# A change to a kernel

A Trainium2 kernel in raw Bass. Each change is traced through the code before it is run; then its result is given, and at the end why.

## The inputs

From the reference program:

~~~python
kernel_name = 'mk_lm_tower_d1_tok_ids2048_r4_52a10f'
~~~

The reference program's inputs, by name, type and shape:

~~~text
x: int32 [8, 256]
L0_tok_embed_low: float32 [50257, 64]
L0_tok_project_up: float32 [512, 64]
L0_attn_W_in: float32 [1536, 512]
L0_attn_b_in: float32 [1536]
L0_attn_W_out: float32 [512, 512]
L0_attn_b_out: float32 [512]
L0_ffn_gate_cp: float32 [8134]
L0_ffn_up_cp: float32 [8134]
L0_ffn_down_cp: float32 [8134]
~~~

## The kernel

This version passes the check below. Parts that the changes do not touch are left out, as marked.

~~~python
# ... lines 1 to 6 stand in the diff
F32 = mybir.dt.float32
F32R = mybir.dt.float32r
U32 = mybir.dt.uint32
U8 = mybir.dt.uint8
ALU = mybir.AluOpType
ACT = mybir.ActivationFunctionType
AX = mybir.AxisListType
P = 128
HID = 512
INTER = 2048
BATCH, SEQ = 8, 256
TOKENS = BATCH * SEQ
RANK = 64
HEADS, HEAD_DIM = 16, 32
EPS = 1e-5
SCALE = float(HEAD_DIM) ** -0.5
MASKED = -1e30
BLOCK_TILES = 4
BLOCK = BLOCK_TILES * P
STEPS = TOKENS // BLOCK
TILES = TOKENS // P
KT = HID // P
MT = INTER // P
BLOCK_SEQS = BLOCK // SEQ
SEQ_TILES = SEQ // P
QUAD = P // HEAD_DIM
GROUPS_A = KT * BLOCK_SEQS
N_WEIGHTS = HID * INTER
N_CTRL = max(16, int(N_WEIGHTS / 128.9))
DEG = 4
# ... lines 37 to 42 left out
FEAT = 32
STACK = 3 * FEAT
U_SCALE = 64.0
GM = MT // GROUPS
# ... lines 47 to 69 left out
def _tables():
    interval, step = _grid()
    rows = interval.reshape(INTER, HID)
    first = rows[:, 0]
    ends = np.array([[np.searchsorted(r, r[0] + 1 + c) for c in range(WINDOWS)] for r in rows])
# ... lines 75 to 78 left out
    group = [[] for _ in range(GROUPS)]
# ... lines 80 to 88 left out
    spare = where >= HID
    where = np.where(spare, (where - HID + 1) * PITCH - 1, where)
    psi = np.zeros((4, INTER, SEGS, DEG))
    phi = np.zeros((5, INTER, WINDOWS))
    for n, i in enumerate(order):
# ... lines 94 to 97 left out
        for c in range(WINDOWS):
            h = start[g, c] + WIN
            if h < HID and rows[i, h] == first[i] + c:
# ... lines 101 to 104 left out
    for g in range(GROUPS):
        for t in range(KT):
            for r in range(P):
                h = where[t, r]
                if t == g and not spare[t, r]:
# ... lines 110 to 118 left out
    for g in range(GROUPS):
        for r in range(P):
            if spare[g, r]:
# ... lines 122 to 126 left out
            n = slice(g * INTER // GROUPS, (g + 1) * INTER // GROUPS)
            side[r, n] = rows[order[n], h] - first[order[n]] - c
# ... lines 129 to 135 left out
    low = np.floor(np.arange(INTER) * step).astype(np.int64)
    kind = low[tile].reshape(GROUPS, GM, P)
    d_starts = [min(int(kind[:, r].min()), D_SEGS - D_WIDE) for r in range(GM)]
    assert all(kind[:, r].max() + 1 < d_starts[r] + D_WIDE for r in range(GM))
    for m in range(MT):
        for r in range(P):
            i = tile[m, r]
            for x in range(2):
                k = low[i] + x
                at = DEG * (k - d_starts[m % GM])
                d_eval[at:at + DEG, m, x, r] = ((i - PITCH * k) / D_SCALE) ** np.arange(DEG)
            d_side[r, m] = interval.reshape(HID, INTER)[:, i] - d_first - low[i]
# ... lines 148 to 152 left out
    f32 = {
        "c_psi": by_partition(psi, 1), "c_phi": by_partition(phi, 1), "c_dpsi": by_partition(d_psi, 1),
        "c_mask": np.tile(causal, (1, QUAD)), "c_ident": np.eye(P),
# ... lines 156 to 162 left out
def _windows(points, starts, width, tiles):
    padded = np.concatenate([points[:1], points, np.repeat(points[-1:], D_WIN)])
    rows = np.stack([padded[s:s + width] for s in starts])
    return np.ascontiguousarray(rows.reshape(tiles, P, width).transpose(1, 0, 2).reshape(P, -1))
def build(nc, a, out, d_starts):
    with ExitStack() as top:
        banks = top.enter_context(nc.psum_tensor("banks", [P, 8, 512], F32))
        bank = [banks[:, n, :] for n in range(8)]
# ... lines 171 to 176 left out
        with ExitStack() as ctx:
            attention(nc, a, ctx, sems, banks, bank, h_all, ident, splines, norm2)
        with ExitStack() as ctx:
            ffn(nc, a, out, ctx, sems, bank, h_all, ident, splines, norm2)
# ... lines 181 to 187 left out
def apart(engine, tick):
    engine.sem_inc(tick, 1)
def attention(nc, a, ctx, sems, banks, bank, h_all, ident, splines, norm2):
    def sb(name, shape, dt=F32, where=ctx):
        return where.enter_context(nc.sbuf_tensor(name, shape, dt))
# ... lines 193 to 204 left out
    bias_qk = sb("bias_qk", [P, 2 * KT])
    bias_v = sb("bias_v", [P, KT])
    bias_out = sb("bias_out", [P, HID])
    mask = sb("mask", [P, QUAD * P], F32R)
# ... lines 209 to 211 left out
    with ExitStack() as prep:
# ... lines 213 to 215 left out
        mask_f = sb("mask_f", [P, QUAD * P], where=prep)
        parts = [(up_f[:, :], up_hi[:, :])] + [(win_f[:, k, :], win_hi[:, k, :]) for k in range(KT)] \
# ... lines 218 to 223 left out
        def _(sp):
# ... lines 225 to 234 left out
            sp.dma_start(bias_qk[:, :], a["b_qk"]).then_inc(const_in, 16)
# ... lines 236 to 239 left out
        def _(pool):
            pool.wait_ge(tok_in, 16)
            for n in range(TILES):
                pool.indirect_dma_start(
                    out=low_all[:, n, :], out_offset=None, in_=a["embed"],
# ... lines 245 to 247 left out
        def _(act):
            for n, (src, hi) in enumerate(parts):
                act.wait_ge(loaded, 16 * (2 + 2 * KT))
                act.activation(hi, src, ACT.Copy).then_inc(split_hi, 1)
# ... lines 252 to 255 left out
        def _(dve):
            for n, (src, hi, lo) in enumerate(rests):
                dve.wait_ge(split_hi, n + 1)
                dve.tensor_tensor(lo, src, hi.bitcast(F32), ALU.subtract).then_inc(split_lo, 1)
# ... lines 260 to 262 left out
    q_hi = sb("q_hi", [P, 2, BLOCK], F32R)
    q_lo = sb("q_lo", [P, 2, BLOCK], F32R)
    k_hi = sb("k_hi", [P, BLOCK_TILES, QUAD, P], F32R)
    k_lo = sb("k_lo", [P, BLOCK_TILES, QUAD, P], F32R)
    v = sb("v", [P, BLOCK_TILES, HID])
    p = sb("p", [P, 2, 3, QUAD, P])
# ... lines 269 to 271 left out
    row_max = sb("row_max", [P, 2, 2, QUAD])
    neg_max = sb("neg_max", [P, 2, 2, QUAD])
    sums = sb("sums", [P, 2, 2, QUAD])
    recips = sb("recips", [P, 2, 2, QUAD])
    stats = sb("stats", [P, BLOCK_TILES, 6])
    mean_var = sb("mean_var", [P, BLOCK_TILES, 2])
    var_eps = sb("var_eps", [P, BLOCK_TILES])
# ... lines 279 to 288 stand in the diff
    turn_bank = [bank[3], bank[4]]
# ... lines 290 to 303 stand in the diff
        pe.matmul(psum_out, hi_t, hi, start=first, stop=False)
# ... lines 305 to 315 stand in the diff
            pe.wait_ge(low2_ready, i + 1)
            for t in range(BLOCK_TILES):
                mm = pe.transpose(spare[:, t * P:(t + 1) * P], low2[:, t, :, :].rearrange("p a r -> p (a r)"),
                                  ident[:, :])
            mm.then_inc(low_mm, 1)
        def embed(i, t):
            if t == 0:
                pe.wait_ge(low_ready, i + 1)
            else:
                pe.wait_ge(h_copied, i * BLOCK_TILES + t)
            tk = slice(t * P, (t + 1) * P)
            pe.matmul(spare[:, :], low_t[:, tk], up_hi[:, :], start=True, stop=False)
            pe.matmul(spare[:, :], low_t[0:RANK, tk], up_lo[:, :], start=False, stop=True).then_inc(h_mm, 1)
        def turn_tokens(i, k):
            if k == 0:
                pe.wait_ge(x_ready, i * BLOCK_TILES + BLOCK_TILES)
            elif not first_step(i):
                pe.wait_ge(xt_done, i * KT + k)
            for t in range(BLOCK_TILES):
# ... lines 335 to 361 stand in the diff
                o = score_banks[:, n, :]
                tq = slice(sq * SEQ + q * P, sq * SEQ + (q + 1) * P)
                if q == k:
                    pe.matmul(o, ident_r[:, :], mask[:, :], start=True, stop=False)
                tk = sq * SEQ_TILES + k
                mm = split3(pe, o, q_hi[:, m % 2, tq], q_lo[:, m % 2, tq],
                            k_hi[:, tk, :, :].rearrange("p h k -> p (h k)"),
                            k_lo[:, tk, :, :].rearrange("p h k -> p (h k)"), q != k, True)
                if n != 1:
                    mm.then_inc(sc_mm, 1)
        def turn(i, g):
            pe.wait_ge(p_normal, i * GROUPS_A + g + 1)
            for n in range(3):
# ... lines 375 to 377 left out
                for hd in range(QUAD):
                    mm = pe.transpose(turn_bank[c % 2][:, hd * P:(hd + 1) * P], p[:, g % 2, n, hd, :], ident[:, :])
                mm.then_inc(pt_mm, 1)
        def values(i, g):
            m, sq = divmod(g, BLOCK_SEQS)
            cols = slice(m * P, (m + 1) * P)
            pe.wait_ge(pt_done, i * 3 * GROUPS_A + 3 * g + 3)
# ... lines 385 to 391 stand in the diff
            mm.then_inc(pv_mm, 1)
        def project_out(i, t):
            if t == 0:
                pe.wait_ge(p_ready, i * GROUPS_A + GROUPS_A)
            if t % SEQ_TILES == 0:
                pe.wait_ge(at_done, i * GROUPS_A + GROUPS_A - BLOCK_SEQS + t // SEQ_TILES + 1)
            tk = slice(t * P, (t + 1) * P)
            for k in range(KT):
                mm = split3(pe, out_bank[t][:, :], at_hi[:, k, tk], at_lo[:, k, tk],
                            wout_hi[:, k, :], wout_lo[:, k, :], k == 0, k == KT - 1)
# ... lines 402 to 446 stand in the diff
                pe.wait_ge(out_done, i * BLOCK_TILES + 2)
                scores(nxt, 0)
            project_out(i, 2)
            project_out(i, 3)
        low_turn(0)
        for t in range(BLOCK_TILES):
# ... lines 453 to 467 stand in the diff
    def _(act):
        def low(i):
            act.wait_ge(low_mm, i + 1)
            act.activation(low_t[:, :], spare[:, :], ACT.Copy).then_inc(low_hi, 1)
        def embedded(i, t):
            act.wait_ge(h_mm, i * BLOCK_TILES + t + 1)
            act.activation(x[:, t, :], spare[:, :], ACT.Copy).then_inc(h_copied, 1)
# ... lines 475 to 491 stand in the diff
                for q in range(SEQ_TILES):
                    blocks = slice(q, 2 * q + 1)
                    e = act.activation(p[:, g % 2, blocks, hd, :], score_banks[:, blocks, hd * P:(hd + 1) * P],
                                       ACT.Exp, bias=neg_max[:, g % 2, q, hd:hd + 1], scale=SCALE,
                                       accum_out=sums[:, g % 2, q, hd:hd + 1])
            e.then_inc(p_ready, 1)
        def attended(i, g):
            m, sq = divmod(g, BLOCK_SEQS)
            act.wait_ge(pv_mm, i * GROUPS_A + g + 1)
            for r in range(QUAD):
                rows = slice(r * HEAD_DIM, (r + 1) * HEAD_DIM)
                act.activation(by_tile(at_hi[rows, m, sq * SEQ:(sq + 1) * SEQ]), o_banks[rows, :, r * P:(r + 1) * P],
# ... lines 504 to 530 stand in the diff
        for t in range(BLOCK_TILES):
# ... lines 532 to 539 stand in the diff
        step(STEPS - 1, False)
# ... lines 541 to 548 stand in the diff
        def inverse_deviation(i):
            pool.wait_ge(stat_ready, i + 1)
            apart(pool, pool_tick)
            pool.tensor_scalar(var_eps[:, :], mean_var[:, :, 1], EPS, None, ALU.add).then_inc(pool_a, 1)
            pool.wait_ge(pool_a, i + 1)
            pool.tensor_tensor(rstd[:, :], var_eps[:, :], minus_half[:, :], ALU.pow).then_inc(rstd_ready, 1)
        def step(i, more):
            for g in range(GROUPS_A):
                pool.wait_ge(recip_ready, i * GROUPS_A + g + 1)
                for n in range(3):
                    part = p[:, g % 2, n, :, :]
                    ins = pool.tensor_tensor(part, part, recips[:, g % 2, min(n, 1), :].unsqueeze(2)
# ... lines 561 to 573 stand in the diff
            step(i, True)
        step(STEPS - 1, False)
        splines.coefficients(pool)
        norm2.rstd_of(pool, 0)
    @block.vector
    def _(dve):
        def look_up(i):
            dve.tensor_copy(low2[:, :, :, :], low_all[:, bass.ds(i * BLOCK_TILES, BLOCK_TILES), :].unsqueeze(2)
                            .broadcast_to([P, BLOCK_TILES, 2, RANK])).then_inc(low2_ready, 1)
        def low(i):
# ... lines 584 to 593 stand in the diff
                st = dve.bn_aggr(mean_var[:, t, :], stats[:, t, :])
            st.then_inc(stat_ready, 1)
        def normalise(i):
            dve.wait_ge(rstd_ready, i + 1)
            for t in range(BLOCK_TILES):
                dve.wait_ge(h_kept, i * BLOCK_TILES + t + 1)
                dve.tensor_scalar(x[:, t, :], x[:, t, :], mean_var[:, t, 0:1], rstd[:, t:t + 1], ALU.subtract,
                                  ALU.mult).then_inc(x_ready, 1)
        def tokens_lo(i, k):
# ... lines 603 to 628 stand in the diff
                src = score_banks[:, q:2 * q + 1, :].rearrange("p b (h k) -> p h b k", h=QUAD)
                dve.tensor_reduce(row_max[:, g % 2, q, :], src, AX.XY, ALU.max).then_inc(max_read, 1)
            dve.wait_ge(max_read, i * 2 * GROUPS_A + 2 * g + 2)
            dve.tensor_scalar(neg_max[:, g % 2, :, :], row_max[:, g % 2, :, :], -SCALE, None,
                              ALU.mult).then_inc(max_ready, 1)
        def over_sums(i, g):
            dve.wait_ge(p_ready, i * GROUPS_A + g + 1)
            dve.reciprocal(recips[:, g % 2, :, :], sums[:, g % 2, :, :]).then_inc(recip_ready, 1)
        def turned(i, g):
            for n in range(3):
                c = 3 * g + n
                dve.wait_ge(pt_mm, i * 3 * GROUPS_A + c + 1)
                dve.tensor_copy(pt[:, g % 2, n, :], turn_bank[c % 2][:, :]).then_inc(pt_done, 1)
        def attended(i, g):
            m, sq = divmod(g, BLOCK_SEQS)
            for r in range(QUAD):
                rows = slice(r * HEAD_DIM, (r + 1) * HEAD_DIM)
                own = slice(sq * SEQ, (sq + 1) * SEQ)
                dve.wait_ge(at_hi_done, (i * GROUPS_A + g) * QUAD + r + 1)
                ins = dve.scalar_tensor_tensor(
                    out=by_tile(at_lo[rows, m, own]), in0=o_banks[rows, :, r * P:(r + 1) * P],
                    scalar=bias_v[rows, m:m + 1], in1=by_tile(at_hi[rows, m, own]).bitcast(F32),
                    op0=ALU.add, op1=ALU.subtract)
            ins.then_inc(at_done, 1)
        def add_out(i, t):
            dve.wait_ge(out_mm, i * BLOCK_TILES + t + 1)
            row = h_all[:, bass.ds(i * BLOCK_TILES + t, 1), :].rearrange("p a n -> p (a n)")
            dve.tensor_tensor(row, out_bank[t][:, :], row, ALU.add).then_inc(out_done, 1)
        def step(i, more):
# ... lines 658 to 696 stand in the diff
                maxima(nxt, 0)
            add_out(i, 2)
            add_out(i, 3)
# ... lines 700 to 711 stand in the diff
            step(i, True)
        step(STEPS - 1, False)
    @block.sync
    def _(sp):
        sp.wait_ge(proj_done, STEPS * JOBS)
# ... lines 717 to 722 left out
def flat(t):
    names = " ".join("abcd"[:len(t.shape) - 1])
    return t[(slice(None),) * len(t.shape)].rearrange(f"p {names} -> p ({names})")
def weighted(engine, link, term, dst, points_of, table_of, taps, shape):
    t = term[:, 0:int(np.prod(shape))].rearrange("p (a b c) -> p a b c", a=shape[0], b=shape[1])
    link(engine.tensor_tensor(dst, points_of(0), table_of(0), ALU.mult))
# ... lines 729 to 734 stand in the diff
    stats = sb("stats2", [P, BLOCK_TILES, 6])
    mean_var = sb("mean_var2", [P, BLOCK_TILES, 2])
    var_eps = sb("var_eps2", [P, BLOCK_TILES])
    minus_half = sb("minus_half2", [P, BLOCK_TILES])
    rstd = sb("rstd2", [P, BLOCK_TILES])
    stat_ready, rstd_ready, x_ready, dve_a, pool_a, dve_tick, pool_tick = sems(
        "stat_ready2", "rstd_ready2", "x_ready2", "dve_a2", "pool_a2", "dve_tick2", "pool_tick2")
    def h_row(i, t):
        return h_all[:, bass.ds(i * BLOCK_TILES + t, 1), :].rearrange("p a n -> p (a n)")
    def moments_of(dve, i):
        for t in range(BLOCK_TILES):
            dve.bn_stats(stats[:, t, :], h_row(i, t)).then_inc(dve_a, 1)
        for t in range(BLOCK_TILES):
            dve.wait_ge(dve_a, i * BLOCK_TILES + t + 1)
            apart(dve, dve_tick)
            ins = dve.bn_aggr(mean_var[:, t, :], stats[:, t, :])
        ins.then_inc(stat_ready, 1)
    def normalise(dve, i, x):
# ... lines 753 to 755 left out
        for t in range(BLOCK_TILES):
            row = h_row(i, t)
# ... lines 758 to 767 left out
            for dst, src in pieces:
                ins = dve.tensor_scalar(dst, src, mean_var[:, t, 0:1], rstd[:, t:t + 1], ALU.subtract, ALU.mult)
            ins.then_inc(x_ready, 1)
    def rstd_of(pool, i):
        if first_step(i):
            pool.memset(minus_half[:, :], -0.5)
        pool.wait_ge(stat_ready, i + 1)
        apart(pool, pool_tick)
# ... lines 776 to 782 stand in the diff
        self.size = 0
        with ExitStack() as ctx:
            def sb(name, shape, dt=F32):
                self.size += 4 * int(np.prod(shape[1:]))
                return ctx.enter_context(nc.sbuf_tensor(name, shape, dt))
            def twice(name, shape):
                loaded = raw(nc, name + "_in", shape)
                return loaded, sb(name, shape, F32R)
            self.d_side = sb("d_side", [P, MT, HID // 4], U32)
            self.psi = sb("psi", [P, 4, MT, SEGS, DEG])
            self.phi = sb("phi", [P, 5, MT, WINDOWS])
            self.points = {w: sb(f"{w}_points", [P, MT, G_WIN]) for w in NAMES}
            self.d_eval_in, self.d_eval = twice("d_eval", [STACK, MT, 2, P])
            self.d_psi = sb("d_psi", [P, 4, KT, D_SEGS, DEG])
            assert 4 * 4 * INTER <= self.size
            self.d_points = sb("d_points", [P, KT, D_WIN])
            self.d_coef = sb("d_coef", [P, KT, D_SEGS * DEG])
            self.term = sb("term", [P, MT * MOM])
            self.coef = {w: sb(f"{w}_coef", [P, MT, FEAT]) for w in NAMES}
            assert 4 * (4 * INTER + BLOCK_TILES * HID) <= self.size
            self.evaluate_in, self.evaluate = twice("evaluate", [STACK, GROUPS, 2, P])
            self.side = sb("side", [P, INTER // 4], U32)
            self.d_thrice = sb("d_thrice", [P, GM, KT, 3, FEAT])
            self.d_stack = sb("d_stack", [STACK, GM, HID], F32R)
        self.a, self.d_starts = a, d_starts
        self.table_in, self.eval_in, self.matrices_ready, self.d_coef_done, self.d_laid_out, self.coef_done, self.link = sems(
            "table_in", "eval_in", "matrices_ready", "d_coef_done", "d_laid_out", "coef_done", "gen_a")
# ... lines 810 to 819 left out
    def as_parts(self, act):
        act.wait_ge(self.eval_in, 16 * 4)
        for src, dst in ((self.evaluate_in, self.evaluate), (self.d_eval_in, self.d_eval)):
            act.activation(flat(dst), flat(src), ACT.Copy).then_inc(self.matrices_ready, 1)
        act.wait_ge(self.d_coef_done, 1)
        for r, first in enumerate(self.d_starts):
            act.activation(self.d_thrice[:, r, :, :, :], self.d_coef[:, :, DEG * first:DEG * first + FEAT]
                           .unsqueeze(2).broadcast_to([P, KT, 3, FEAT]), ACT.Copy).then_inc(self.d_laid_out, 1)
    def coefficients(self, pool):
# ... lines 829 to 833 left out
        pool.sem_inc(self.d_coef_done, 1)
# ... lines 835 to 842 left out
        pool.sem_inc(self.coef_done, 1)
def ffn(nc, a, out, ctx, sems, bank, h_all, ident, splines, norm2):
    def sb(name, shape, dt=F32, where=ctx):
        return where.enter_context(nc.sbuf_tensor(name, shape, dt))
# ... lines 847 to 861 left out
    (xt_mm, xt_hi_done, xt_done, feat_mm, feat_hi, feat_done, gu_mm, silu_done, prod_done, act_hi_done, act_done,
# ... lines 863 to 865 left out
    h_row, x_ready = norm2.h_row, norm2.x_ready
    LN_AT, BASIS_AT = 9, 14
    with ExitStack() as gen:
# ... lines 869 to 875 left out
        for w in NAMES:
            for g in range(GROUPS):
                n = slice(g * INTER // GROUPS, (g + 1) * INTER // GROUPS)
# ... lines 879 to 881 left out
        def schedule(turn, job):
            for t in range(GM):
                turn(t)
            for j in range(len(jobs)):
                if j % 2 == 0 and GM + j // 2 < len(turns):
                    turn(GM + j // 2)
                job(j)
        def rest_done(j):
            return (lo_vector, j // 3 + 1) if j % 3 == 2 else (lo_pool, j + 1 - (j + 1) // 3)
        def rest(engine, j):
            engine.wait_ge(hi_done, j + 1)
            engine.tensor_tensor(jobs[j][5], w_f[:, j % W_BUFS, :], jobs[j][4].bitcast(F32),
                                 ALU.subtract).then_inc(rest_done(j)[0], 1)
        block = gen.enter_context(nc.Block())
        @block.sync
        def _(sp):
# ... lines 898 to 900 left out
        def _(pe):
            def turn(t):
# ... lines 903 to 908 left out
                for n, rows in enumerate(turns[t][0]):
                    mm = pe.transpose(bank[t % 2][0:STACK, n * P:(n + 1) * P],
                                      rows.rearrange("p c f -> p (c f)"), ident[:, :])
                mm.then_inc(turn_mm, 1)
            def job(j):
                t, coefs, matrices = jobs[j][0:3]
                pe.wait_ge(far_lo, t + 1)
                if j >= 3:
                    pe.wait_ge(picked, j - 2)
                for x in range(2):
                    mm = pe.matmul(bank[2 + 2 * (j % 3) + x][:, :], matrices[:, x, :], coefs, start=True, stop=True)
                mm.then_inc(evaluated, 1)
            pe.wait_ge(splines.matrices_ready, 2)
            schedule(turn, job)
        @block.scalar
        def _(act):
            def turn(t):
                act.wait_ge(turn_mm, t + 1)
                act.activation(turns[t][1], bank[t % 2][0:STACK, :], ACT.Copy).then_inc(far_hi, 1)
# ... lines 928 to 932 left out
            def job(j):
                act.wait_ge(evaluated, j + 1)
                if j >= W_BUFS:
                    act.wait_ge(*rest_done(j - W_BUFS))
                act.activation(w_f[:, j % W_BUFS, :], bank[2 + 2 * (j % 3)][:, :], ACT.Copy).then_inc(copied, 1)
                if j > 0:
                    copy_hi(j - 1)
                if j == LN_AT - 2:
                    act.wait_ge(turn_mm, GM + GROUPS)
                    lay_out("up")
# ... lines 943 to 946 left out
            schedule(turn, job)
            copy_hi(len(jobs) - 1)
        @block.vector
        def _(dve):
            def turn(t):
                low = slice(2 * FEAT, STACK)
                dve.wait_ge(far_hi, t + 1)
                dve.tensor_tensor(turns[t][1][low, :], bank[t % 2][low, :], turns[t][1][low, :].bitcast(F32),
                                  ALU.subtract).then_inc(far_lo, 1)
            def job(j):
                dve.wait_ge(copied, j + 1)
                dve.copy_predicated(w_f[:, j % W_BUFS, :], jobs[j][3],
                                    bank[3 + 2 * (j % 3)][:, :]).then_inc(picked, 1)
                if j > 0 and (j - 1) % 3 == 2:
                    rest(dve, j - 1)
                if j == LN_AT:
                    dve.wait_ge(laid_out, len(NAMES))
                    norm2.normalise(dve, 0, x)
                if j == BASIS_AT:
                    dve.wait_ge(basis_in, 32)
                    for src, dst in ((basis_hi_in, basis_hi), (basis_lo_in, basis_lo)):
                        dve.tensor_copy(flat(dst), flat(src))
            dve.wait_ge(splines.eval_in, 16 * 4)
            schedule(turn, job)
            rest(dve, len(jobs) - 1)
        @block.gpsimd
        def _(pool):
# ... lines 974 to 979 left out
    acc = bank[0:4]
    front = bank[4:8]
    block = ctx.enter_context(nc.Block())
    @block.tensor
    def _(pe):
        def turn(i, g):
            for t in range(BLOCK_TILES):
                mm = pe.transpose(front[g][:, t * P:(t + 1) * P], x[:, t, g * P:(g + 1) * P], ident[:, :])
            mm.then_inc(xt_mm, 1)
        def step(i, more):
            pe.wait_ge(xt_done, i * KT + KT)
            for g in range(GROUPS):
                for k in range(KT):
                    for n, (w, y) in enumerate(((basis_hi, xt_hi), (basis_hi, xt_lo), (basis_lo, xt_hi))):
# ... lines 994 to 996 left out
            def gate_up(m):
# ... lines 998 to 1004 left out
                cols = slice(m * P, (m + 1) * P)
                for n, w in enumerate(NAMES):
                    o = front[2 * (m % 2) + n][:, :]
                    pe.matmul(o, near_hi[w][:, cols], xt_hi[:, g, :], start=True, stop=False)
                    pe.matmul(o, near_lo[w][:, cols], xt_hi[:, g, :], start=False, stop=False)
                    pe.matmul(o, near_hi[w][:, cols], xt_lo[:, g, :], start=False, stop=False)
                    mm = pe.matmul(o, far[w][:, cols], feat[:, g, :], start=False, stop=True)
                mm.then_inc(gu_mm, 1)
            def down(m):
                pe.wait_ge(act_done, i * MT + m + 1)
                for t in range(BLOCK_TILES):
                    tk = slice(t * P, (t + 1) * P)
# ... lines 1017 to 1019 left out
                    pe.matmul(acc[t][:, :], act_hi[:, m % 2, tk], down_hi[:, m, :], start=first, stop=False)
                    pe.matmul(acc[t][:, :], act_lo[:, m % 2, tk], down_hi[:, m, :], start=False, stop=False)
                    mm = pe.matmul(acc[t][:, :], act_hi[:, m % 2, tk], down_lo[:, m, :], start=False, stop=last)
                mm.then_inc(down_mm, 1)
            for m in range(MT + 2):
                if m < MT:
                    gate_up(m)
                elif more:
                    n = m - MT
                    if n == 0:
                        pe.wait_ge(x_ready, (i + 1) * BLOCK_TILES + BLOCK_TILES)
# ... lines 1031 to 1035 left out
        pe.wait_ge(x_ready, BLOCK_TILES)
# ... lines 1037 to 1043 left out
    def _(act):
        def turned(i, g):
            act.wait_ge(xt_mm, i * KT + g + 1)
            act.activation(xt_hi[:, g, :], front[g][:, :], ACT.Copy).then_inc(xt_hi_done, 1)
# ... lines 1048 to 1074 left out
    def _(pool):
        with pool.Fori(1, STEPS) as i:
            norm2.rstd_of(pool, i)
    @block.vector
    def _(dve):
        def turned(i, g):
            dve.wait_ge(xt_hi_done, i * KT + g + 1)
            dve.tensor_tensor(xt_lo[:, g, :], front[g][:, :], xt_hi[:, g, :].bitcast(F32),
                              ALU.subtract).then_inc(xt_done, 1)
        def step(i, more):
            for g in range(GROUPS):
                mid = slice(FEAT, 2 * FEAT)
                dve.wait_ge(feat_hi, i * GROUPS + g + 1)
                dve.tensor_tensor(feat[mid, g, :], front[g][mid, :], feat[mid, g, :].bitcast(F32),
                                  ALU.subtract).then_inc(feat_done, 1)
            def split_lo(m):
                dve.wait_ge(act_hi_done, i * MT + m + 1)
                dve.tensor_tensor(act_lo[:, m % 2, :], act_f[:, m % 2, :], act_hi[:, m % 2, :].bitcast(F32),
                                  ALU.subtract).then_inc(act_done, 1)
            for m in range(MT):
# ... lines 1095 to 1099 left out
                if more and m == MT // 2:
                    norm2.moments_of(dve, i + 1)
                if more and m == MT // 2 + 3:
                    norm2.normalise(dve, i + 1, x)
# ... lines 1104 to 1108 left out
            for t in range(BLOCK_TILES):
                dve.tensor_tensor(h_row(i, t), acc[t][:, :], h_row(i, t), ALU.add).then_inc(out_ready, 1)
# ... lines 1111 to 1117 left out
    def _(sp):
        rows = out.rearrange("b s d -> (b s) d")
        with sp.Fori(0, STEPS) as i:
            for t in range(BLOCK_TILES):
                sp.wait_ge(out_ready, i * BLOCK_TILES + t + 1)
                sp.dma_start(rows[bass.ds(i * BLOCK + t * P, P), :], h_row(i, t)).then_inc(stored, 16)
        sp.wait_ge(stored, 16 * TILES)
def kernel(x, L0_tok_embed_low, L0_tok_project_up, L0_attn_W_in, L0_attn_b_in, L0_attn_W_out, L0_attn_b_out,
           L0_ffn_gate_cp, L0_ffn_up_cp, L0_ffn_down_cp):
    import concourse.bacc as bacc
# ... lines 1128 to 1149 left out
~~~

## The check

Each version is built for the chip and then run in the instruction-level simulator with its race detector on. The run must end, and the outputs must be finite and agree with the reference within bounds. A version can fail by a data race, a semaphore race, a deadlock, NaN or inf, wrong values, a read of memory that it has not written, or a refusal by the build. The simulator fills memory that was never written with NaN and refuses most reads of bytes that still belong to an earlier tile.

## Change 1, to the kernel above

~~~diff
--- before.py
+++ after.py
@@ -1,6 +1,5 @@
 from contextlib import ExitStack
 from math import comb
-from types import SimpleNamespace
 import numpy as np
 import concourse.bass as bass
 from concourse import mybir
@@ -279,10 +278,10 @@
     minus_half = sb("minus_half", [P, BLOCK_TILES])
     rstd = sb("rstd", [P, BLOCK_TILES])
     (low2_ready, low_mm, low_hi, low_ready, h_mm, h_copied, h_kept, stat_ready, rstd_ready, x_ready, xt_mm, xt_hi_done,
-     xt_done, proj_mm, proj_hi, proj_done, sc_mm, max_read, max_ready, p_ready, recip_ready, p_normal, pt_mm,
+     xt_done, proj_mm, proj_hi, proj_done, k_ready, sc_mm, max_read, max_ready, p_ready, recip_ready, p_normal, pt_mm,
      pt_done, pv_mm, at_hi_done, at_done, out_mm, out_done, keys_clear, dve_a, pool_a, dve_tick, pool_tick) = sems(
         "low2_ready", "low_mm", "low_hi", "low_ready", "h_mm", "h_copied", "h_kept", "stat_ready", "rstd_ready",
-        "x_ready", "xt_mm", "xt_hi_done", "xt_done", "proj_mm", "proj_hi", "proj_done", "sc_mm", "max_read",
+        "x_ready", "xt_mm", "xt_hi_done", "xt_done", "proj_mm", "proj_hi", "proj_done", "k_ready", "sc_mm", "max_read",
         "max_ready", "p_ready", "recip_ready", "p_normal", "pt_mm", "pt_done", "pv_mm", "at_hi_done",
         "at_done", "out_mm", "out_done", "keys_clear", "dve_a", "pool_a", "dve_tick", "pool_tick")
     score_banks = banks[:, 0:3, :]
@@ -290,14 +289,13 @@
     o_banks = banks[:, 5:7, :]
     spare = bank[7]
     out_bank = [bank[0], bank[1], bank[3], bank[4]]
-    FIRST_JOBS = BLOCK_TILES + 2
-    JOBS = BLOCK_TILES + 2 * KT
+    ORDER = (("q", 0, bank[7]), ("k", 0, bank[7]), ("v", 0, bank[5]), ("v", 1, bank[6]), ("q", 1, bank[7]),
+             ("k", 1, bank[7]), ("v", 2, bank[5]), ("v", 3, bank[6]), ("q", 2, bank[7]), ("k", 2, bank[7]),
+             ("q", 3, bank[7]), ("k", 3, bank[7]))
+    JOBS = len(ORDER)
+    PLACE = {(what, n): j for j, (what, n, _) in enumerate(ORDER)}
+    WITH_GROUP = [PLACE[("q", 1)], PLACE[("k", 1)], PLACE[("q", 2)], PLACE[("k", 2)], PLACE[("q", 3)], PLACE[("k", 3)]]
     BLOCKS = ((0, 0), (1, 0), (1, 1))
-    def job(j):
-        if 2 <= j < FIRST_JOBS:
-            return j - 2, None, None, bank[(7, 5, 6, 5)[j - 2]]
-        m, is_k = divmod(j if j < 2 else j - BLOCK_TILES, 2)
-        return None, m, is_k, spare
     def xt_bank(i, k):
         return bank[k] if first_step(i) else spare
     def split3(pe, psum_out, hi_t, lo_t, hi, lo, first, last):
@@ -305,11 +303,9 @@
         pe.matmul(psum_out, lo_t, hi, start=False, stop=False)
         return pe.matmul(psum_out, hi_t, lo, start=False, stop=last)
     block = ctx.enter_context(nc.Block())
-    HIS = KT * (1 + QUAD)
+    HIS = KT * (1 + 2 * QUAD)
     LN_AT = 4
     XT_AT = 6
-    def copies(m, is_k):
-        return m * (1 + QUAD) + 1 + is_k * QUAD
     @block.tensor
     def _(pe):
         def low_turn(i):
@@ -335,27 +331,27 @@
                 mm = pe.transpose(xt_bank(i, k)[:, t * P:(t + 1) * P], x[:, t, k * P:(k + 1) * P], ident[:, :])
             mm.then_inc(xt_mm, 1)
         def project(i, j):
-            t, m, is_k, o = job(j)
+            what, m, o = ORDER[j]
             if j == 0:
                 pe.wait_ge(xt_done, i * KT + KT)
-            if j == 1 or j >= FIRST_JOBS:
-                pe.wait_ge(proj_done, i * JOBS + j)
-            if j == 5:
-                pe.wait_ge(proj_done, i * JOBS + 4)
             for k in range(KT):
-                if t is not None:
-                    tk, cols = slice(t * P, (t + 1) * P), slice(2 * HID, 3 * HID)
+                if what == "v":
+                    tk, cols = slice(m * P, (m + 1) * P), slice(2 * HID, 3 * HID)
                     mm = split3(pe, o[:, :], xt_hi[:, k, tk], xt_lo[:, k, tk],
                                 win_hi[:, k, cols], win_lo[:, k, cols], k == 0, k == KT - 1)
                 else:
-                    cols = slice(is_k * HID + m * P, is_k * HID + (m + 1) * P)
+                    at = (what == "k") * HID + m * P
+                    cols = slice(at, at + P)
                     mm = split3(pe, o[:, :], win_hi[:, k, cols], win_lo[:, k, cols],
                                 xt_hi[:, k, :], xt_lo[:, k, :], k == 0, k == KT - 1)
             mm.then_inc(proj_mm, 1)
+        def tile_read(i, what, n):
+            pe.wait_ge(proj_done, i * JOBS + PLACE[(what, n)] + 1)
         def scores(i, g):
             m, sq = divmod(g, BLOCK_SEQS)
             if sq == 0:
-                pe.wait_ge(proj_done, i * JOBS + (FIRST_JOBS + 2 * m if m else 2))
+                tile_read(i, "q", m)
+            pe.wait_ge(k_ready, (i * KT + m) * BLOCK_SEQS + sq + 1)
             if g > 0:
                 pe.wait_ge(p_ready, i * GROUPS_A + g)
             for n, (q, k) in enumerate(BLOCKS):
@@ -385,7 +381,7 @@
             if g > 0:
                 pe.wait_ge(at_done, i * GROUPS_A + g)
             else:
-                pe.wait_ge(proj_done, i * JOBS + FIRST_JOBS)
+                tile_read(i, "v", BLOCK_TILES - 1)
             for n, (q, k) in enumerate(BLOCKS):
                 mm = pe.matmul(o_banks[:, q, :], v[:, sq * SEQ_TILES + k, cols], pt[:, g % 2, n, :],
                                start=k == 0, stop=q == k)
@@ -402,45 +398,57 @@
             mm.then_inc(out_mm, 1)
         def step(i, more):
             nxt = i + 1
-            for j in range(2, FIRST_JOBS):
-                project(i, j)
             for g in range(GROUPS_A):
-                if g > 0:
+                if g == 0:
+                    project(i, PLACE[("v", 0)])
+                    if more:
+                        tile_read(i, "k", 0)
+                        low_turn(nxt)
+                    project(i, PLACE[("v", 1)])
+                    if more:
+                        pe.wait_ge(low_ready, nxt + 1)
+                    else:
+                        tile_read(i, "k", 0)
+                    project(i, PLACE[("q", 1)])
+                else:
                     scores(i, g)
-                if g < JOBS - FIRST_JOBS:
-                    if more and g == 1:
-                        pe.wait_ge(low_ready, nxt + 1)
-                    if more and 2 <= g <= 4:
-                        pe.wait_ge(h_copied, nxt * BLOCK_TILES + (1, 3, 4)[g - 2])
-                    project(i, FIRST_JOBS + g)
+                    if g < len(WITH_GROUP):
+                        before = ORDER[WITH_GROUP[g] - (3 if g == 2 else 1)]
+                        tile_read(i, before[0], before[1])
+                        if more and g % 2 == 1:
+                            pe.wait_ge(h_copied, nxt * BLOCK_TILES + (1, 3, 4)[g // 2])
+                        project(i, WITH_GROUP[g])
                 if g == 1 and not first_step(i):
                     pe.wait_ge(out_done, i * BLOCK_TILES)
                 if g >= 1:
                     turn(i, g - 1)
-                if more and g == 2:
-                    pe.wait_ge(proj_done, i * JOBS + FIRST_JOBS + g + 1)
-                    embed(nxt, 1)
+                if g == 1:
+                    tile_read(i, "v", 1)
+                    project(i, PLACE[("v", 2)])
+                    project(i, PLACE[("v", 3)])
+                if more and g in (2, 4):
+                    tile_read(i, "q", 1 + g // 2)
+                    embed(nxt, 1 if g == 2 else 3)
                 if more and g >= XT_AT:
                     if g == XT_AT:
-                        pe.wait_ge(proj_done, i * JOBS + JOBS)
+                        tile_read(i, "k", KT - 1)
                     turn_tokens(nxt, 2 * (g - XT_AT))
                 if g >= 2:
                     values(i, g - 2)
-                if more and g in (0, 1, 3):
-                    pe.wait_ge(proj_done, i * JOBS + FIRST_JOBS + g + 1)
-                if more and g == 0:
-                    low_turn(nxt)
-                if more and 1 <= g <= 3:
-                    embed(nxt, (0, 2, 3)[g - 1])
+                if more and g in (0, 2):
+                    if g == 0:
+                        tile_read(i, "q", 1)
+                    embed(nxt, g)
                 if more and g >= XT_AT:
                     turn_tokens(nxt, 2 * (g - XT_AT) + 1)
-            if more:
-                project(nxt, 0)
             values(i, GROUPS_A - 2)
             if more:
-                project(nxt, 1)
+                project(nxt, PLACE[("q", 0)])
             turn(i, GROUPS_A - 1)
             project_out(i, 0)
+            if more:
+                tile_read(nxt, "q", 0)
+                project(nxt, PLACE[("k", 0)])
             project_out(i, 1)
             values(i, GROUPS_A - 1)
             if more:
@@ -453,15 +461,18 @@
             embed(0, t)
         for k in range(KT):
             turn_tokens(0, k)
-        project(0, 0)
-        project(0, 1)
+        project(0, PLACE[("q", 0)])
+        tile_read(0, "q", 0)
+        project(0, PLACE[("k", 0)])
         scores(0, 0)
         step(0, True)
         with pe.Fori(1, STEPS - 1) as i:
             step(i, True)
         step(STEPS - 1, False)
-    def head_keys(t, r):
-        return t[r * HEAD_DIM:(r + 1) * HEAD_DIM, :, r, :]
+    def head_keys(t, r, sq):
+        return t[r * HEAD_DIM:(r + 1) * HEAD_DIM, sq * SEQ_TILES:(sq + 1) * SEQ_TILES, r, :]
+    def copies(m, sq, r):
+        return m * (1 + 2 * QUAD) + 1 + sq * QUAD + r + 1
     def by_tile(ap):
         return ap.rearrange("p (t k) -> p t k", k=P)
     @block.scalar
@@ -475,17 +486,18 @@
         def tokens_hi(i, k):
             act.wait_ge(xt_mm, i * KT + k + 1)
             act.activation(xt_hi[:, k, :], xt_bank(i, k)[:, :], ACT.Copy).then_inc(xt_hi_done, 1)
-        def projected(i, j):
-            _, m, is_k, src = job(j)
+        def queries(i, m):
+            j = PLACE[("q", m)]
             act.wait_ge(proj_mm, i * JOBS + j + 1)
-            b = bias_qk[:, is_k * KT + m:is_k * KT + m + 1]
-            if not is_k:
-                act.activation(q_hi[:, m % 2, :], src[:, :], ACT.Identity, bias=b).then_inc(proj_hi, 1)
-            else:
-                for r in range(QUAD):
-                    rows = slice(r * HEAD_DIM, (r + 1) * HEAD_DIM)
-                    act.activation(head_keys(k_hi, r), by_tile(src[rows, :]), ACT.Identity,
-                                   bias=b[rows, :]).then_inc(proj_hi, 1)
+            act.activation(q_hi[:, m % 2, :], ORDER[j][2][:, :], ACT.Identity,
+                           bias=bias_qk[:, m:m + 1]).then_inc(proj_hi, 1)
+        def keys(i, m, sq):
+            j = PLACE[("k", m)]
+            act.wait_ge(proj_mm, i * JOBS + j + 1)
+            for r in range(QUAD):
+                rows = slice(r * HEAD_DIM, (r + 1) * HEAD_DIM)
+                act.activation(head_keys(k_hi, r, sq), by_tile(ORDER[j][2][rows, sq * SEQ:(sq + 1) * SEQ]),
+                               ACT.Identity, bias=bias_qk[rows, KT + m:KT + m + 1]).then_inc(proj_hi, 1)
         def exponentials(i, g):
             act.wait_ge(max_ready, i * GROUPS_A + g + 1)
             for hd in range(QUAD):
@@ -504,27 +516,32 @@
                                ACT.Identity, bias=bias_v[rows, m:m + 1]).then_inc(at_hi_done, 1)
         def step(i, more):
             nxt = i + 1
+            if more:
+                low(nxt)
             for g in range(GROUPS_A):
                 exponentials(i, g)
-                if g < JOBS - FIRST_JOBS:
-                    projected(i, FIRST_JOBS + g)
-                if more and g == 2:
-                    embedded(nxt, 1)
+                if g < len(WITH_GROUP):
+                    if g % 2 == 0:
+                        queries(i, 1 + g // 2)
+                    else:
+                        keys(i, 1 + g // 2, 0)
+                if more and g in (2, 4):
+                    embedded(nxt, 1 if g == 2 else 3)
                 if more and g >= XT_AT:
                     tokens_hi(nxt, 2 * (g - XT_AT))
                 if g >= 2:
                     attended(i, g - 2)
-                if more and g == 0:
-                    low(nxt)
-                if more and 1 <= g <= 3:
-                    embedded(nxt, (0, 2, 3)[g - 1])
+                if g < len(WITH_GROUP) and g % 2 == 1:
+                    keys(i, 1 + g // 2, 1)
+                if more and g in (0, 2):
+                    embedded(nxt, g)
                 if more and g >= XT_AT:
                     tokens_hi(nxt, 2 * (g - XT_AT) + 1)
-            if more:
-                projected(nxt, 0)
             attended(i, GROUPS_A - 2)
             if more:
-                projected(nxt, 1)
+                queries(nxt, 0)
+                keys(nxt, 0, 0)
+                keys(nxt, 0, 1)
             attended(i, GROUPS_A - 1)
         act.wait_ge(keys_clear, 2)
         low(0)
@@ -532,8 +549,9 @@
             embedded(0, t)
         for k in range(KT):
             tokens_hi(0, k)
-        projected(0, 0)
-        projected(0, 1)
+        queries(0, 0)
+        keys(0, 0, 0)
+        keys(0, 0, 1)
         step(0, True)
         with act.Fori(1, STEPS - 1) as i:
             step(i, True)
@@ -541,8 +559,8 @@
         splines.as_parts(act)
     @block.gpsimd
     def _(pool):
-        def keep(i):
-            for t in range(BLOCK_TILES):
+        def keep(i, tiles):
+            for t in tiles:
                 pool.wait_ge(h_copied, i * BLOCK_TILES + t + 1)
                 pool.tensor_tensor(h_all[:, bass.ds(i * BLOCK_TILES + t, 1), :].rearrange("p a n -> p (a n)"),
                                    x[:, t, :], bias_out[:, :], ALU.add).then_inc(h_kept, 1)
@@ -561,13 +579,14 @@
                                              .broadcast_to([P, QUAD, P]), ALU.mult)
                 ins.then_inc(p_normal, 1)
                 if more and g == LN_AT - 1:
-                    keep(i + 1)
+                    keep(i + 1, range(BLOCK_TILES - 1))
                 if more and g == LN_AT:
                     inverse_deviation(i + 1)
+                    keep(i + 1, range(BLOCK_TILES - 1, BLOCK_TILES))
         pool.memset(minus_half[:, :], -0.5)
         pool.memset(k_hi[:, :, :, :].rearrange("p a b c -> p (a b c)").bitcast(F32), 0.0).then_inc(keys_clear, 1)
         pool.memset(k_lo[:, :, :, :].rearrange("p a b c -> p (a b c)").bitcast(F32), 0.0).then_inc(keys_clear, 1)
-        keep(0)
+        keep(0, range(BLOCK_TILES))
         inverse_deviation(0)
         step(0, True)
         with pool.Fori(1, STEPS - 1) as i:
@@ -584,10 +603,10 @@
             dve.wait_ge(low_hi, i + 1)
             dve.tensor_tensor(low_t[RANK:, :], spare[RANK:, :], low_t[RANK:, :].bitcast(F32),
                               ALU.subtract).then_inc(low_ready, 1)
+        def moment_of(i, t):
+            dve.wait_ge(h_copied, i * BLOCK_TILES + t + 1)
+            dve.bn_stats(stats[:, t, :], x[:, t, :]).then_inc(dve_a, 1)
         def moments_of(i):
-            for t in range(BLOCK_TILES):
-                dve.wait_ge(h_copied, i * BLOCK_TILES + t + 1)
-                dve.bn_stats(stats[:, t, :], x[:, t, :]).then_inc(dve_a, 1)
             for t in range(BLOCK_TILES):
                 dve.wait_ge(dve_a, i * BLOCK_TILES + t + 1)
                 apart(dve, dve_tick)
@@ -603,26 +622,26 @@
             dve.wait_ge(xt_hi_done, i * KT + k + 1)
             dve.tensor_tensor(xt_lo[:, k, :], xt_bank(i, k)[:, :], xt_hi[:, k, :].bitcast(F32),
                               ALU.subtract).then_inc(xt_done, 1)
-        def projected(i, j):
-            t, m, is_k, src = job(j)
-            if t is not None:
-                dve.wait_ge(proj_mm, i * JOBS + j + 1)
-                dve.tensor_copy(v[:, t, :], src[:, :]).then_inc(proj_done, 1)
-                return
-            b = bias_qk[:, is_k * KT + m:is_k * KT + m + 1]
-            if not is_k:
-                dve.wait_ge(proj_hi, i * HIS + copies(m, is_k))
-                dve.scalar_tensor_tensor(out=q_lo[:, m % 2, :], in0=src[:, :], scalar=b,
-                                         in1=q_hi[:, m % 2, :].bitcast(F32), op0=ALU.add,
-                                         op1=ALU.subtract).then_inc(proj_done, 1)
-            else:
-                for r in range(QUAD):
-                    rows = slice(r * HEAD_DIM, (r + 1) * HEAD_DIM)
-                    dve.wait_ge(proj_hi, i * HIS + copies(m, is_k) - QUAD + r + 1)
-                    ins = dve.scalar_tensor_tensor(
-                        out=head_keys(k_lo, r), in0=by_tile(src[rows, :]), scalar=b[rows, :],
-                        in1=head_keys(k_hi, r).bitcast(F32), op0=ALU.add, op1=ALU.subtract)
-                ins.then_inc(proj_done, 1)
+        def v_tile(i, t):
+            j = PLACE[("v", t)]
+            dve.wait_ge(proj_mm, i * JOBS + j + 1)
+            dve.tensor_copy(v[:, t, :], ORDER[j][2][:, :]).then_inc(proj_done, 1)
+        def queries(i, m):
+            dve.wait_ge(proj_hi, i * HIS + m * (1 + 2 * QUAD) + 1)
+            dve.scalar_tensor_tensor(out=q_lo[:, m % 2, :], in0=ORDER[PLACE[("q", m)]][2][:, :],
+                                     scalar=bias_qk[:, m:m + 1], in1=q_hi[:, m % 2, :].bitcast(F32), op0=ALU.add,
+                                     op1=ALU.subtract).then_inc(proj_done, 1)
+        def keys(i, m, sq):
+            for r in range(QUAD):
+                rows = slice(r * HEAD_DIM, (r + 1) * HEAD_DIM)
+                dve.wait_ge(proj_hi, i * HIS + copies(m, sq, r))
+                ins = dve.scalar_tensor_tensor(
+                    out=head_keys(k_lo, r, sq), in0=by_tile(ORDER[PLACE[("k", m)]][2][rows, sq * SEQ:(sq + 1) * SEQ]),
+                    scalar=bias_qk[rows, KT + m:KT + m + 1], in1=head_keys(k_hi, r, sq).bitcast(F32), op0=ALU.add,
+                    op1=ALU.subtract)
+            ins.then_inc(k_ready, 1)
+            if sq == BLOCK_SEQS - 1:
+                dve.sem_inc(proj_done, 1)
         def maxima(i, g):
             for q in range(SEQ_TILES):
                 dve.wait_ge(sc_mm, i * 2 * GROUPS_A + 2 * g + q + 1)
@@ -658,39 +677,47 @@
             nxt = i + 1
             if more:
                 look_up(nxt)
-            for j in range(2, FIRST_JOBS):
-                projected(i, j)
-                if j == 2:
-                    over_sums(i, 0)
+            v_tile(i, 0)
+            if more:
+                low(nxt)
+            v_tile(i, 1)
             for g in range(GROUPS_A):
                 if g > 0:
                     maxima(i, g)
                     turned(i, g - 1)
+                if g < len(WITH_GROUP):
+                    if g % 2 == 0:
+                        queries(i, 1 + g // 2)
+                    else:
+                        keys(i, 1 + g // 2, 0)
+                if more and g >= XT_AT:
+                    tokens_lo(nxt, 2 * (g - XT_AT))
+                over_sums(i, g)
+                if g >= 2:
+                    attended(i, g - 2)
+                if g < len(WITH_GROUP) and g % 2 == 1:
+                    keys(i, 1 + g // 2, 1)
+                if g == 1:
+                    v_tile(i, 2)
+                    v_tile(i, 3)
+                if more and 1 <= g <= LN_AT:
+                    moment_of(nxt, g - 1)
                 if more and g == LN_AT:
                     moments_of(nxt)
-                if g < JOBS - FIRST_JOBS:
-                    projected(i, FIRST_JOBS + g)
-                if more and g >= XT_AT:
-                    tokens_lo(nxt, 2 * (g - XT_AT))
-                if g > 0:
-                    over_sums(i, g)
-                if g >= 2:
-                    attended(i, g - 2)
-                if more and g == 0:
-                    low(nxt)
                 if more and g == LN_AT + 1:
                     normalise(nxt)
                 if more and g >= XT_AT:
                     tokens_lo(nxt, 2 * (g - XT_AT) + 1)
-            if more:
-                projected(nxt, 0)
             attended(i, GROUPS_A - 2)
             if more:
-                projected(nxt, 1)
+                queries(nxt, 0)
             turned(i, GROUPS_A - 1)
             if not more:
                 norm2.moments_of(dve, 0)
             add_out(i, 0)
+            if more:
+                keys(nxt, 0, 0)
+                keys(nxt, 0, 1)
             add_out(i, 1)
             attended(i, GROUPS_A - 1)
             if more:
@@ -700,12 +727,15 @@
         dve.wait_ge(keys_clear, 2)
         look_up(0)
         low(0)
+        for t in range(BLOCK_TILES):
+            moment_of(0, t)
         moments_of(0)
         normalise(0)
         for k in range(KT):
             tokens_lo(0, k)
-        projected(0, 0)
-        projected(0, 1)
+        queries(0, 0)
+        keys(0, 0, 0)
+        keys(0, 0, 1)
         maxima(0, 0)
         step(0, True)
         with dve.Fori(1, STEPS - 1) as i:
@@ -729,6 +759,9 @@
     for m in range(1, taps):
         link(engine.tensor_tensor(t, points_of(m), table_of(m), ALU.mult))
         link(engine.tensor_tensor(dst, dst, t, ALU.add))
+class Parts:
+    def __init__(self, **parts):
+        self.__dict__.update(parts)
 def second_norm(nc, ctx, sems, h_all):
     def sb(name, shape):
         return ctx.enter_context(nc.sbuf_tensor(name, shape, F32))
@@ -776,7 +809,7 @@
         pool.tensor_scalar(var_eps[:, :], mean_var[:, :, 1], EPS, None, ALU.add).then_inc(pool_a, 1)
         pool.wait_ge(pool_a, i + 1)
         pool.tensor_tensor(rstd[:, :], var_eps[:, :], minus_half[:, :], ALU.pow).then_inc(rstd_ready, 1)
-    return SimpleNamespace(h_row=h_row, moments_of=moments_of, normalise=normalise, rstd_of=rstd_of, x_ready=x_ready)
+    return Parts(h_row=h_row, moments_of=moments_of, normalise=normalise, rstd_of=rstd_of, x_ready=x_ready)
 NAMES = ("gate", "up")
 class Splines:
     def __init__(self, nc, a, sems, d_starts):
~~~

### Trace

**1. The diff, hunk by hunk.**
- `SimpleNamespace` gives way to class `Parts`: Python only.
- New semaphore `k_ready`.
- `ORDER`, `PLACE`, `WITH_GROUP` replace `job`: q0=0, k0=1, v0=2, v1=3, q1=4, k1=5, v2=6, v3=7, q2=8, k2=9, q3=10, k3=11; JOBS=12; `WITH_GROUP`=[4,5,8,9,10,11]. q and k use bank 7, v uses banks 5, 6.
- `HIS` = 4·9 = 36.
- PE `project` loses its `proj_done` waits; new `tile_read`; `scores` waits on `k_ready`; `values` waits on v3.
- PE step reordered; prologue rewritten with `tile_read`.
- `head_keys` and `copies` take `sq`.
- ACT `queries`, `keys`; step reordered.
- Pool `keep` split: tiles 0–2 at g=3, tile 3 at g=4.
- DVE `moment_of`, `v_tile`, `queries`, `keys` with `dve.sem_inc(proj_done, 1)`; step reordered.

**2. Counts.** DVE raises `proj_done` in the order q0, k0, v0, v1, q1 (g0), k1, v2, v3 (g1), q2, k2, q3, k3: twelve, as in `ORDER`. `proj_hi` per m: one query, then 4+4 keys; `copies(0,0,0)`=2, `copies(3,1,3)`=27+1+4+3+1=36=HIS. ACT order q0, k0/0, k0/1, q1, k1/0, k1/1 agrees. `k_ready` rises 8 per step; `scores(i,7)` waits (4i+3)·2+2 = 8i+8. `dve_a`: `moment_of` at g=1..4 gives tiles 0..3, then `moments_of`. All totals agree.

**3. What does `dve.sem_inc(proj_done, 1)` certify?** The lines are:
`ins.then_inc(k_ready, 1)` / `if sq == BLOCK_SEQS - 1: dve.sem_inc(proj_done, 1)`.
Before the change the increment was `ins.then_inc(proj_done, 1)`, attached to the last read of the bank. Now it stands alone, with no `dve.wait_ge(k_ready, …)` in front of it. The Trainium skill, page "PSUM — Partial Sum Buffer", states that a sequencer-only instruction waits only for dispatch of earlier instructions, so a trailing increment is not a completion signal. The four `scalar_tensor_tensor` reads of bank 7, columns 256:512, may still be in flight when `proj_done` moves.

**4. Who relies on it? Step 0, g=0 on PE.** Prologue: `scores(0,0)` waits `k_ready` ≥ 1, which covers only `keys(0,0,0)`, columns 0:256. Then `project(0, v0)` into bank 5, `tile_read(0,"k",0)` (`proj_done` ≥ 2), and `low_turn(1)`, whose transposes write `spare[:, t*P:(t+1)*P]`, all of bank 7.
- Value 2 is first reached by the bare `sem_inc` after `keys(0,0,1)`.
- The other wait, `pe.wait_ge(low2_ready, i + 1)` = 2, comes from `look_up(1)`. On DVE the order is `keys(0,0,1)`, `maxima(0,0)`, `look_up(1)`. Inside `maxima`, `dve.wait_ge(max_read, …2)` waits for later DVE reduces, and `look_up` has `.then_inc(low2_ready, 1)` attached.
- That page calls the VectorE queue strict FIFO, so an attached increment on a later DVE instruction plausibly covers the earlier reads. This use is covered as far as FIFO reaches.

**5. The other uses of a k count.**
- g=2, `tile_read(k1)` (before = ORDER[8−3] = k1), then `project(q2)` into bank 7. Earlier on PE, `turn(i,0)` at g=1, and `scores(i,2)` waits `k_ready` ≥ 8i+3, only `keys(1,0)`, and `p_ready` ≥ 2. `keys(i,1,1)` on DVE sits in g=1 after `over_sums(i,1)`. The wait on v1 (value 4) is older. ACT `exponentials(1)` depends on `maxima(1)`, which precedes `keys(1,1)`. No wait on an attached DVE increment later than `keys(1,1)` precedes `project(q2)`. Only `proj_done` ≥ 12i+6 orders it.
- So at i=0, g=2: DVE reads bank 7 columns 256:512 in `keys(0,1,1)`; PE writes the whole bank with `start=True` once the bare increment lands. `split3` begins at once, since j≠0 has no wait. The bare increment does not order the read before the write.
- g=4: before = ORDER[9] = k2, then `project(q3)`; `scores(4)` needs `k_ready` ≥ 5 only. Same gap.
- g=6: `tile_read(k3)`, then `turn_tokens(nxt,0)` into `spare`; `x_ready` comes from `normalise` at DVE g=5, after `keys(3,1)`, attached. Covered.
- Last step, g=0: `tile_read(k0)` then `project(q1)` into bank 7; `scores(i,0)` waits `out_done` ≥ 4(i−1)+2 from `add_out(1)`, after the keys. Covered.

A further point: `proj_done` now mixes attached increments (q1 at g0, v2 right after) with a sequencer one. q1's increment is long complete by then (`tile_read(q1)` gates `project(k1)`, which gates the keys), and v2's comes later, so value 6 has one source; the fault is the unordered access rather than an ambiguous count.

**6. Is there a deadlock ahead of it? Step 0.**
- g=0: PE `low_ready` ≥ 2 needs ACT `low(1)` (first in its step) and DVE `low(1)` after `v_tile(0)`; met. `project(q1)`, then `tile_read(q1)` needs ACT `exponentials(0)`, `queries(1)`, DVE `v_tile(1)`, `queries(1)`; met. `embed(1,0)`, ACT `embedded(1,0)`.
- g=1: `scores(1)` `k_ready` 2; `h_copied` ≥ 5; `project(k1)`; `turn(0)` needs `p_normal` 1 via `over_sums(0)`; met. DVE: `maxima(1)`, `turned(0)`, keys, `v_tile(2)`, `v_tile(3)`; PE issued v2, v3 after `turn(0)`.
- g=2: `embed(1,1)` waits `h_copied` 5, `embed(1,2)` waits 6, from ACT `embedded(nxt,1)` before `attended(0)`; met. DVE `moment_of(1,1)` waits 6.
- g=3: `h_copied` ≥ 7 from `embedded(nxt,2)`. g=4: `embed(1,3)` waits 7; Pool `inverse_deviation` waits `stat_ready` from DVE g=4, which waits `h_copied` 8; ACT gives it after `queries(3)`. g=5: PE waits 8. No cycle forms.

**7. Does the k projection overwrite keys still in use?** ACT `keys(m,0)` at g=1 writes tiles 0–1 of `k_hi` after `proj_mm` of k1, issued behind `scores(0)` and `scores(1)`; matmuls finish in program order by "TensorE: Matmul & The Clock Gate". Closed by `act.wait_ge(proj_mm, …)`.

**8. ACT and DVE on bank 7 together in keys.** At g=1 ACT `keys(1,1)` reads columns 256:512 of quadrant r while DVE `keys(1,0)` reads columns 0:256 of the same quadrant. ACT waits only on `proj_mm`; at g=1 there is no `attended` between its two calls, and in the prologue `keys(0,0,0)`, `keys(0,0,1)` are adjacent. DVE's r=0 read starts at `proj_hi` ≥ 2; ACT's sq=1, r=0 read is its sixth increment, with no wait on DVE. The PSUM page states that two engines on one bank × quadrant collide, read against read and at disjoint columns included. The old code had one ACT read per quadrant, then DVE's. This conflict arises already in the prologue.

**9. Banks 5, 6.** v0/v1 of step i follow `values(i−1,7)`; `project_out(i−1,2)` waits `at_done` ≥ 8(i−1)+8. v2/v3 follow `tile_read(v1)`; `values(0)` follows `tile_read(v3)`. Ordered.

**10. Weighing.** First met is the unordered ACT/DVE pair on bank 7 in the prologue keys (step 8), a bank conflict. Second is the PE overwrite of bank 7 at g=2 against DVE's reads, ordered only by a bare `sem_inc` (step 5). Both are data races; counts agree and no deadlock precedes them. The forecast is a data race on bank 7.

Verdict before the run: it fails with a data race (chance of passing: 22 in 100).

### Result

The version failed with a data race.

~~~text
PsumBankConflict: PSUM bank conflict (core 0): DVE READ(banks) and the earlier Activation READ(banks) both use PSUM bank 7, partitions 0-31, and nothing orders them: the earlier instruction is Activation instruction #26 and engine DVE is only synchronized with Activation instructions through #22.
Prior Instruction I-1916 : ACT Activation wait:S[proj_mm]>=2 out=[dt.float32r@k_hi_set+1024:[[2048, 32], [512, 2], [1, 128]]] in=[dt.float32@banks_set+3840:[[4096, 32], [1, 256]], dt.float32@bias_qk_set+4:[[8, 32], [1, 1]], 1, 0] func=ActivationFunctionType.Identity  update:S[proj_hi]++1
Current Instruction I-2831 : DVE TensorScalarPtr wait:S[proj_hi]>=2 out=[dt.float32r@k_lo_set:[[2048, 32], [512, 2], [1, 128]]] in=[dt.float32@banks_set+3584:[[4096, 32], [1, 256]], dt.float32@bias_qk_set+4:[[8, 32], [1, 1]], dt.float32@k_hi_set:[[2048, 32], [512, 2], [1, 128]]] op0=AluOpType.add reverse0=False op1=AluOpType.subtract reverse1=False apply_transpose=False is_tensor_scalar_addr=False is_scalar_tensor_tensor=True is_tensor_tensor_scan=False negate_second_output=False 
~~~

## Trying a fix

Step 8 found it: DVE's `keys(0, 0, 0)`, released at `proj_hi` ≥ 2, reads bank 7, partitions 0-31, unordered against Activation instruction #26, the sq=1, r=0 read. DVE must wait for ACT's last read of that quadrant. Step 5's bare `sem_inc` likewise needs a completion wait.

~~~diff
--- before.py
+++ after.py
@@ -635,5 +635,5 @@
             for r in range(QUAD):
                 rows = slice(r * HEAD_DIM, (r + 1) * HEAD_DIM)
-                dve.wait_ge(proj_hi, i * HIS + copies(m, sq, r))
+                dve.wait_ge(proj_hi, i * HIS + copies(m, BLOCK_SEQS - 1, r))
                 ins = dve.scalar_tensor_tensor(
                     out=head_keys(k_lo, r, sq), in0=by_tile(ORDER[PLACE[("k", m)]][2][rows, sq * SEQ:(sq + 1) * SEQ]),
@@ -642,4 +642,5 @@
             ins.then_inc(k_ready, 1)
             if sq == BLOCK_SEQS - 1:
+                dve.wait_ge(k_ready, (i * KT + m) * BLOCK_SEQS + BLOCK_SEQS)
                 dve.sem_inc(proj_done, 1)
         def maxima(i, g):
~~~

For r=0, m=0 the wait becomes `proj_hi` ≥ 6, so both ACT reads of a quadrant precede either DVE read. `proj_done` then follows the eight completed DVE reads. The new risk is a cycle: at g=3 and g=5 ACT's second half follows `attended(i, g - 2)`, but that needs only `turned(i, g - 2)`, `over_sums(i, g - 1)` and `attended(i, g - 3)`, all earlier on DVE. Counts stay as traced; a hidden second race remains possible. Chance of passing: 80 in 100.

The patched version passed the check.

The pass confirms that the first-half reads of VectorE now follow both ScalarE reads of a quadrant; the patched version was not run on a chip. The patch cures the fault. Within a quadrant it gives up ScalarE's second half running beside VectorE's first; in different quadrants the two may still overlap. The wait before `sem_inc` was not tested alone. The forecast's "needs only" is false: `values(i, g - 2)` also stands behind `project`, which needs `queries(i, 1 + g // 2)`, still earlier on VectorE. It stands behind `turn(i, g - 1)` too, three lines of which are left out, so the absence of a cycle through them rests on the pass alone.

## Why change 1 failed

The rule comes from the Trainium skill, page "PSUM — Partial Sum Buffer": two engines on one bank × quadrant at once collide, read against read and at disjoint columns included. In the earlier passing kernel ScalarE read each quadrant once, over all 512 columns, so VectorE's `proj_hi` wait covered that read. By that page a chip is harmed whenever the reads overlap: status 1004 and mostly wrong data (not run).

The trace in hindsight. Step 8 decided it, and its counts hold. The second fault, the bare `sem_inc` of steps 3 and 5, was not reached by the failing run. The patched version puts a wait on `k_ready` before it, and whether the check would report the bare form was not run. The covered cases in steps 4 and 5 rest on VectorE queue order standing for completion order. So does the patch, since only the last of four reads carries `k_ready`, and so did the earlier passing kernel, with `ins.then_inc(proj_done, 1)` on the last of four; no chip run tested it. Step 6 passed over left-out lines in `turn`.

To carry over. When a PSUM evacuation shared by ScalarE and VectorE is split into column halves of one bank, check that the two engines' reads of a quadrant are ordered across the halves: either the leading engine's second half waits for the other engine's first, or the other engine's first half waits for the leading engine's second. Disjoint columns and read-only access do not separate two engines; different banks or different quadrants do. A write needs the same order as a read.
